# A change to a kernel

A Trainium2 kernel in raw Bass. Each change is traced through the code before it is run; then its result is given, and at the end why.

## The inputs

The reference program's inputs, by name, type and shape:

~~~text
x: float32 [64, 32, 256]
ctx_512: float32 [64, 257, 64]
L0_xattn_Wq: float32 [256, 256]
L0_xattn_Wkv_expand: float32 [512, 64]
L0_xattn_Wout: float32 [256, 256]
L0_attn_g_norm: float32 [256]
L0_attn_Wq: float32 [256, 2048]
L0_attn_Wkv: float32 [256, 256]
L0_attn_Wout: float32 [2048, 256]
L0_attn_g_out: float32 [256]
L0_ffn_Wr: float32 [16, 256]
L0_ffn_br: float32 [16]
L0_ffn_W1: float32 [1024, 256]
L0_ffn_W2: float32 [256, 1024]
L1_xattn_Wq: float32 [2048, 256]
L1_xattn_w_kc_q: float32 [16, 128, 192]
L1_xattn_w_kc_kv: float32 [16, 128, 64]
L1_xattn_W_qr: float32 [16, 192, 64]
L1_xattn_W_kr: float32 [16, 64, 64]
L1_xattn_Wo: float32 [256, 2048]
L1_attn_Wq: float32 [16, 256, 16]
L1_attn_bq: float32 [16, 16]
L1_attn_Wk: float32 [4, 256, 16]
L1_attn_bk: float32 [4, 16]
L1_attn_Wv: float32 [4, 256, 16]
L1_attn_bv: float32 [4, 16]
L1_ffn_router_w: float32 [256, 8]
L1_ffn_gate_w: float32 [8, 256, 512]
L1_ffn_up_w: float32 [8, 256, 512]
L1_ffn_down_w: float32 [8, 512, 256]
~~~

## The kernel

This version passes the check below. Parts that the changes do not touch are left out, as marked.

~~~python
# ... lines 1 to 6 stand in the diff
U32 = mybir.dt.uint32
ALU = mybir.AluOpType
ACT = mybir.ActivationFunctionType
X_AXIS = mybir.AxisListType.X
P = 128
BATCH, SEQ, DIM = 64, 32, 256
KEYS, CTX = 257, 64
TOKENS = BATCH * SEQ
TILES = TOKENS // P
TB = P // SEQ
KC = DIM // P
HEADS = 16
HD = DIM // HEADS
GROUPS = 4
PER = HEADS // GROUPS
# ... lines 22 to 27 left out
C_QMASK = 128
# ... lines 29 to 36 left out
C_SEL = 608
# ... lines 38 to 45 left out
class Link:
    def __init__(self, engine, semaphore, per):
        self.engine, self.semaphore, self.per = engine, semaphore, per
# ... lines 49 to 57 left out
def run_steps(engine, step, first, last, full_from, full_to, unroll=2, tiles=TILES):
    def alone(i):
        step(i, i % 2, lambda d: 0 <= i + d < tiles)
    for i in range(first, full_from):
        alone(i)
    count = (full_to - full_from + 1) // unroll * unroll
    with engine.Fori(full_from, full_from + count - unroll + 1, unroll) as r:
        for k in range(unroll):
            step(r + k if k else r, (full_from + k) % 2, lambda d: True)
    for i in range(full_from + count, last + 1):
        alone(i)
def row(tensor, t):
    return tensor[:, bass.ds(t, 1), :].rearrange("p a n -> p (a n)")
class Moments:
    LAST_LINKS = 12
    MANY_LINKS = 14
    def __init__(self, nc, sb, consts):
        self.nc, self.consts = nc, consts
        self.stats = sb("row_stats", [P, TILES, 6])
        self.carrier = sb("carrier", [P, 1])
        self.moments = sb("moments", [P, TILES, 2])
        self.work = sb("moments_work", [P, 8 * TILES])
        self.factors = self.work[:, 7 * TILES:8 * TILES]
# ... lines 81 to 84 left out
    def roots(self, engine, semaphore, eps, scale=1.0, tiles=range(TILES), x=None, fresh=None):
# ... lines 86 to 118 left out
class RowNorm:
    LINKS = 12
    def __init__(self, nc, sb, name, consts, eps):
        self.nc = nc
        self.eps = consts[:, C_LN + eps:C_LN + eps + 1]
        self.stats = sb(name + "_stats", [P, 6])
        self.carrier = sb(name + "_carrier", [P, 1])
        self.moments = sb(name + "_moments", [P, 2])
        self.work = sb(name + "_work", [P, 8])
        self.root = Root(nc, self.work)
# ... lines 129 to 136 left out
class Root:
    LINKS = 9
    MAGIC = 0x5F3759DF
    def __init__(self, nc, work, n=1, columns=None):
        columns = range(n) if columns is None else columns
        self.nc, self.n = nc, len(columns)
        self.links = self.LINKS if self.n == 1 else self.LINKS + 3
        self.v, self.guess, self.y0, self.a, self.y1, self.y2, self.b, self.y3 = (
            work[:, k * n + columns.start:k * n + columns.stop] for k in range(8))
# ... lines 146 to 163 left out
def wait_count(engine, semaphore, count):
    if not isinstance(count, int) or count > 0:
        engine.wait_ge(semaphore, count)
def small_attention(nc, name, scope, moments, x_sb, consts, ident, ident16, causal16, made, loaded, cross, w,
                    ctx32=None, beside=None, front=None):
    sb, pb, sem = scope(name)
# ... lines 170 to 174 left out
    xnT = [sb(f"xnT{u}", [P, KC, P]) for u in range(2)]
# ... lines 176 to 181 left out
    v_stage = [nc.dram_tensor(f"{name}_v_stage{u}", (P, own, block_w), F32, kind="Internal").ap() for u in range(2)]
# ... lines 183 to 190 left out
    ps_T, ps_q, ps_pT, ps_o = pb("ps_T"), pb("ps_q"), pb("ps_pT"), pb("ps_o")
# ... lines 192 to 197 left out
    blank, xn_ready, turned, xnT_ready = sem("blank"), sem("xn_ready"), sem("turned"), sem("xnT_ready")
# ... lines 199 to 204 left out
    o_turned, oT_ready, out_made, x_ready = (sem(n) for n in ("o_turned", "oT_ready", "out_made", "x_ready"))
    stats_taken = sem("stats_taken")
    dve_roots, dve_rest, dve_next, taken, dve_s1, dve_s2 = (sem(n) for n in ("dve_roots", "dve_rest", "dve_next", "taken", "dve_s1", "dve_s2"))
    with nc.Block() as block:
        @block.sync
        def _(sp):
            if cross:
                front.sync(sp)
            sp.wait_ge(blank, 4)
            for t in range(TILES):
                u = t % 2
                sp.wait_ge(v_ready, t + 1)
                wait_count(sp, v_in[u], 64 * (t // 2))
                sp.dma_start(v_stage[u], v_rows[u][:, :, :, :].rearrange("p r g d -> p r (g d)")).then_inc(v_staged, 16)
                sp.wait_ge(v_staged, 16 * t + 16)
                wait_count(sp, o_made, t - 1)
                for r in range(PER):
                    sp.dma_start(v_blocks[u][SEQ * r:SEQ * r + SEQ, :, r, :, :].rearrange("k b g d -> k b (g d)"),
                                 v_stage[u][:, r % own, :].rearrange("(b k) n -> k b n", b=TB)).then_inc(v_in[u], 16)
        @block.gpsimd
        def _(pool):
            def normalise(t):
                if t == TILES - 1:
                    pool.wait_ge(dve_roots, Moments.LAST_LINKS)
                wait_count(pool, turned, t)
                nc.gpsimd.tensor_scalar(xn[:, :], x_sb[:, t, :], moments.moments[:, t, 0:1], moments.factors[:, t:t + 1],
                                        ALU.subtract, ALU.mult).then_inc(xn_ready, 1)
# ... lines 232 to 254 left out
        def _(pe):
            for s, n in made:
                pe.wait_ge(s, n)
            def keep_busy(products):
                for n in range(products):
                    nc.tensor.matmul(ps_o[:, 0:DIM], ident, consts[:, 0:DIM], start=True, stop=True)
# ... lines 261 to 263 left out
            def turn(t):
                pe.wait_ge(xn_ready, t + 1)
                if not cross:
                    wait_count(pe, q1_ready, t)
                for c in range(KC):
                    last = nc.tensor.transpose(ps_T[:, c * P:(c + 1) * P], xn[:, c * P:(c + 1) * P], ident)
                last.then_inc(turned, 1)
# ... lines 271 to 297 left out
            def scores(t):
# ... lines 299 to 308 left out
                for m in range(KC):
                    for b in range(TB):
                        for p in range(2):
                            half = slice(64 * p, 64 * p + 64)
                            rows = slice(b * SEQ, (b + 1) * SEQ)
# ... lines 314 to 349 left out
            def step(i, u, live):
# ... lines 351 to 379 left out
        def _(act):
# ... lines 381 to 383 left out
            def turned_out(t, u):
                act.wait_ge(turned, t + 1)
                last = nc.scalar.copy(xnT[u][:, :, :], ps_T[:, 0:DIM].rearrange("p (c t) -> p c t", c=KC))
                if cross:
                    last = nc.scalar.copy(ctxT[u][:, :], row(ctx32, t))
                last.then_inc(xnT_ready, 1)
# ... lines 390 to 407 left out
            def outs_out(t):
                act.wait_ge(o_turned, t + 1)
                nc.scalar.copy(oT[:, :, :], ps_oT.rearrange("p (c t) -> p c t", c=KC)).then_inc(oT_ready, 1)
# ... lines 411 to 413 left out
            if cross:
                act.wait_ge(front.got_ctx[0], 32)
# ... lines 416 to 425 left out
            def step(i, u, live):
                if cross and isinstance(i, int) and i == 1:
                    act.wait_ge(front.got_ctx[1], 32)
# ... lines 429 to 444 left out
        def _(dve):
            s1, s2 = Link(dve, dve_s1, 1), Link(dve, dve_s2, 1)
            if cross:
                front.statistics(dve, 0)
                dve.wait_ge(front.stats_taken, 1)
# ... lines 450 to 458 left out
            def queries_out(t):
                dve.wait_ge(q_made, t + 1)
                mask = consts[:, C_QMASK:C_QMASK + PER]
# ... lines 462 to 470 left out
            def values_out(t, u):
                dve.wait_ge(kv_made, t + 1)
                wait_count(dve, v_staged, 16 * (t - 1))
                nc.vector.tensor_tensor(v_rows[u][:, 0, :, 0:HD], ps_v[0].rearrange("p (g d) -> p g d", g=GROUPS),
                                        w["bv"][:, :].rearrange("p (g d) -> p g d", g=GROUPS), ALU.add).then_inc(v_ready, 1)
            def outs_ready(t):
# ... lines 477 to 480 left out
                wait_count(dve, o_turned if cross else x_ready, t)
                nc.vector.tensor_tensor(outs[:, :, :], o_view[:, :, 0:HD], inverse[:, :].unsqueeze(2).to_broadcast([P, HEADS, HD]),
                                        ALU.mult).then_inc(o_ready, 1)
            def residual(t):
                if cross:
                    dve.wait_ge(out_made, t + 1)
                    nc.vector.tensor_tensor(row(x_sb, t), row(x_sb, t), ps_out, ALU.add).then_inc(x_ready, 1)
                dve.wait_ge(x_ready, t + 1)
# ... lines 489 to 507 left out
            def normalise(t):
                wait_count(dve, turned, t)
                moments.apply(t, row(x_sb, t), xn[:, :]).then_inc(xn_ready, 1)
            def step(i, u, live):
# ... lines 512 to 518 left out
                if live(2) and cross:
                    normalise(i + 2)
                    if isinstance(i, int) and i == -2:
                        front.casts()
                    elif isinstance(i, int) and i < 2:
                        front.statistics(dve, i + 2)
# ... lines 525 to 529 left out
                    softmax_rest(i)
                if live(1):
                    if cross:
                        queries_out(i + 1)
                    else:
# ... lines 535 to 542 stand in the diff
                if not cross and isinstance(i, int) and i == TILES:
                    dve.wait_ge(xn_ready, TILES)
                    dve.wait_ge(taken, 2)
# ... lines 546 to 555 stand in the diff
        self.made16, self.stats_taken = sem("made16"), sem("stats_taken")
    def sync(self, sp):
        d = self.d
        x = d["x"].rearrange("(c p) n -> p c n", p=P)
        ctx = d["ctx32"].rearrange("c (t k) -> c t k", t=TILES)
        halves = (slice(0, CTX), slice(CTX, 2 * CTX))
# ... lines 562 to 566 left out
        sp.dma_start(self.a_q[:, :, :], d["a_wq"].rearrange("(c p) n -> p c n", p=P)).then_inc(self.got_a, 16)
        for half in halves:
            sp.dma_start(self.a_kv[half, 0, :], d["a_wkv"]).then_inc(self.got_a, 16)
        for half in halves:
            sp.dma_start(self.ctx32[half, 0:X_PART, :], ctx[:, 0:X_PART, :]).then_inc(self.got_ctx[0], 16)
# ... lines 572 to 574 left out
        sp.dma_start(self.a_o[:, :, :], d["a_wo"].rearrange("(c p) n -> p c n", p=P)).then_inc(self.got_late, 16)
        for half in halves:
            sp.dma_start(self.ctx32[half, X_PART:TILES, :], ctx[:, X_PART:TILES, :]).then_inc(self.got_ctx[1], 16)
        sp.dma_start(self.consts[:, C_LOWER:C_ALL], d["consts"][:, C_LOWER:C_ALL]).then_inc(self.got_tables, 16)
    def statistics(self, dve, n):
        dve.wait_ge(self.got_x[n], 16)
        for t in range(n * X_PART, (n + 1) * X_PART):
            last = self.moments.take(t, self.x_sb[:, t, :])
        last.then_inc(self.stats_taken, 1)
    def casts(self):
        v = self.nc.vector
# ... lines 586 to 594 stand in the diff
    xnT = [sb(f"xnT{u}", [P, KC, P]) for u in range(2)]
    qT = sb("qT", [P, TB, GROUPS, PER * SEQ])
    qT_squared = sb("qT_squared", [P, TB, GROUPS, PER * SEQ])
    ones = sb("ones", [P, SEQ])
    k_squared = sb("k_squared", [P, DH])
# ... lines 600 to 621 left out
    ps_q = [pb("ps_q0"), pb("ps_q1")]
    ps_o = [pb(f"ps_o{b}") for b in range(TB)]
    ps_scores, ps_norms, ps_T = ps_o[0:3]
    ps_out, ps_kv = pb("ps_out"), pb("ps_kv")
# ... lines 626 to 628 left out
    names = ("xn_ready turned xnT_ready ones_ready k_made v_made k_sum_ready v_ready k_normed k_turned kT_ready q_made q_ready "
             "squares_ready scores_made scores_out scaled_ready exps_ready probs_ready o_made oT_ready out_made x_ready "
             "dve_roots dve_next taken dve_begun dve_chain dve_tail dve_out").split()
    s = {n: sem(n) for n in names}
    with nc.Block() as block:
        @block.tensor
        def _(pe):
            for semaphore, n in loaded:
                pe.wait_ge(semaphore, n)
            def queries(t, u, g):
                if g == 0:
                    pe.wait_ge(s["xnT_ready"], t + 1)
# ... lines 641 to 647 left out
            def turn(t):
                pe.wait_ge(s["xn_ready"], t + 1)
                for c in range(KC):
                    last = nc.tensor.transpose(ps_T[:, c * P:(c + 1) * P], xn[:, c * P:(c + 1) * P], ident)
                last.then_inc(s["turned"], 1)
# ... lines 653 to 667 left out
            def scores(t):
                pe.wait_ge(s["kT_ready"], t + 1)
                pe.wait_ge(s["q_ready"], 4 * t + 4)
                for b in range(TB):
                    rows = slice(b * SEQ, (b + 1) * SEQ)
# ... lines 673 to 675 left out
                for b in range(TB):
                    rows = slice(b * SEQ, (b + 1) * SEQ)
# ... lines 678 to 680 left out
            def weigh(t, u):
                pe.wait_ge(s["probs_ready"], t + 1)
                for b in range(TB):
                    rows = slice(SEQ * b, SEQ * (b + 1))
                    nc.tensor.matmul(ps_o[b][:, :], v[u][rows, :], probsT[rows, :], start=True, stop=True).then_inc(s["o_made"], 1)
            def finish(t, heads=range(HEADS)):
                if heads[0] == 0:
                    wait_count(pe, s["x_ready"], of_tile(t, t, t - 1))
# ... lines 689 to 693 left out
                if heads[-1] == HEADS - 1:
                    last.then_inc(s["out_made"], 1)
            def keep_busy(products, bank=ps_out):
                for n in range(products):
                    nc.tensor.matmul(bank[:, :], ident, consts[:, 0:512], start=True, stop=True)
            keep_busy(1)
            pe.wait_ge(s["ones_ready"], 1)
            def step(i, u, live):
# ... lines 702 to 710 left out
                if live(2):
                    pe.wait_ge(s["xnT_ready"], i + 3)
# ... lines 713 to 734 left out
        def _(act):
# ... lines 736 to 744 left out
            def turned_out(t, u):
                act.wait_ge(s["turned"], t + 1)
                nc.scalar.copy(xnT[u][:, :, :], ps_T[:, 0:DIM].rearrange("p (c t) -> p c t", c=KC)).then_inc(s["xnT_ready"], 1)
# ... lines 748 to 754 left out
            def outputs_out(t, b):
                act.wait_ge(s["o_made"], 4 * t + b + 1)
                nc.scalar.copy(of_tile(t, oT, oT_last)[:, :, b, :], ps_o[b][:, :].rearrange("p (h q) -> p h q", h=HEADS)).then_inc(s["oT_ready"], 1)
# ... lines 758 to 760 left out
            def step(i, u, live):
# ... lines 762 to 790 left out
        def _(dve):
# ... lines 792 to 798 left out
            for semaphore, n in loaded:
                dve.wait_ge(semaphore, n)
            def normalise(t):
                wait_count(dve, s["turned"], t)
                moments.apply(t, row(x_sb, t), xn[:, :]).then_inc(s["xn_ready"], 1)
            def out_statistics(t):
                dve.wait_ge(s["out_made"], t + 1)
# ... lines 806 to 845 left out
            def residual(t):
# ... lines 847 to 849 left out
                nc.vector.scalar_tensor_tensor(out=row(x_sb, t), in0=out_scaled[:, :], scalar=root.y3[:, of_out:of_out + 1],
                                               in1=row(x_sb, t), op0=ALU.mult, op1=ALU.add).then_inc(s["x_ready"], 1)
                out_link.end()
                dve.wait_ge(s["x_ready"], t + 1)
# ... lines 854 to 857 left out
            def step(i, u, live):
                if live(2):
                    normalise(i + 2)
# ... lines 861 to 873 left out
                    softmax_tail(i)
                if isinstance(i, int) and i == -1:
                    moments.roots(dve, s["dve_roots"], EPS_LN2, 1.0 + LN_EPS, LAST_TWO, x_sb)
                if isinstance(i, int) and i == TILES - 1:
                    dve.wait_ge(s["xn_ready"], TILES)
# ... lines 879 to 908 stand in the diff
                pe.wait_ge(semaphore, n)
            def turn(t):
                pe.wait_ge(s["xn_ready"], t + 1)
# ... lines 912 to 996 stand in the diff
                wait_count(dve, s["turned"], t)
                moments.apply(t, row(x_sb, t), xn[:, :]).then_inc(s["xn_ready"], 1)
            def choose(t):
                square = [P, blocks, blocks]
                dve.wait_ge(s["logits_made"], t + 1)
                router.tile(t)
                router(nc.vector.tensor_tensor(logits[:, :], ps_router[:, 0:blocks], br[:, :], ALU.add))
                own, other = logits[:, :].unsqueeze(2).to_broadcast(square), logits[:, :].unsqueeze(1).to_broadcast(square)
                nc.vector.tensor_tensor(above[:, :, :], other, own, ALU.is_gt)
                router(nc.vector.tensor_tensor(level[:, :, :], other, own, ALU.is_ge))
                router(nc.vector.tensor_tensor(tied[:, :, :], level[:, :, :],
# ... lines 1008 to 1019 stand in the diff
                nc.vector.tensor_tensor(row(x_sb, t), row(x_sb, t), ps_out[:, 0:DIM], ALU.add).then_inc(s["x_ready"], 1)
# ... lines 1021 to 1037 stand in the diff
def fold_weights(nc, name, scope, moments, consts, ident, loaded, raw, a_w, b_w, lastT, last_roped, early, tables_d, ctx_d):
    sb, pb, sem = scope(name)
    half, pairs, fours = HEADS // 2, HEADS // 2, HEADS // 4
    r1 = [sb(f"r1_{g}", [QC, 2, half * DC]) for g in range(2)]
    r2T = [sb(f"r2T_{g}", [P, fours, HK]) for g in range(2)]
    r2 = [sb(f"r2_{g}", [HK, half * DC]) for g in range(2)]
    aT = [sb(f"aT_{k}", [P, 2, DIM]) for k in range(fours)]
    last_cos = sb("last_cos", [BATCH, CTX])
    last_sin = sb("last_sin", [BATCH, CTX])
    last_twice = sb("last_twice", [BATCH, 2, CTX])
    ps = [pb(f"ps{n}") for n in range(8)]
# ... lines 1049 to 1053 left out
    s = {n: sem(n) for n in names}
    with nc.Block() as block:
        @block.gpsimd
        def _(pool):
            for semaphore, n in loaded:
                pool.wait_ge(semaphore, n)
            low, high = slice(0, CTX // 2), slice(CTX // 2, CTX)
            kv = raw["last"]
            cos = consts[0:BATCH, C_LASTCOS:C_LASTCOS + CTX]
            sin = consts[0:BATCH, C_LASTSIN:C_LASTSIN + CTX]
# ... lines 1064 to 1073 left out
        def _(sp):
            early.load_tables(sp, tables_d)
            for t in range(2):
                early.load_keys(sp, ctx_d, t, t)
            sp.wait_ge(s["last_ready"], 2)
            sp.dma_start(last_roped, last_twice[:, 0, :]).then_inc(s["stored"], 16)
            sp.wait_ge(s["stored"], 16)
        @block.tensor
        def _(pe):
            mm = nc.tensor.matmul
            for semaphore, n in loaded:
# ... lines 1085 to 1157 left out
        def _(dve):
# ... lines 1159 to 1176 left out
        def _(act):
# ... lines 1178 to 1198 left out
class RopedKeys:
    SLOTS = CTX // 8
    def __init__(self, nc, sem, wide, narrow):
        self.nc = nc
        wide = wide.rearrange("p c n -> p (c n)")
        narrow = narrow.rearrange("p c n -> p (c n)")
        row = self.SLOTS * CTX
        self.cos, self.sin = wide[:, 0:row], wide[:, row:2 * row]
        self.kv_raw = [wide[:, 2 * row:3 * row], wide[:, 3 * row:4 * row]]
        self.kv_cos, self.kv_sin = (narrow[:, n * row:(n + 1) * row].rearrange("p (j d) -> p j d", d=CTX) for n in range(2))
        self.kv_twice = narrow[:, 2 * row:4 * row].rearrange("p (j n d) -> p j n d", n=2, d=CTX)
        self.s = {n: sem(n) for n in "raw_in0 raw_in1 tables_in pool_products twice_ready".split()}
# ... lines 1211 to 1221 left out
    def multiply(self, pool, t, u, products_free):
# ... lines 1223 to 1226 left out
        half = self.SLOTS // 2
        raw, cos, sin = (tile.rearrange("p (j d) -> p j d", d=CTX) for tile in (self.kv_raw[u], self.cos, self.sin))
# ... lines 1229 to 1241 left out
def latent_attention(nc, name, scope, moments, x_sb, consts, ident, early, ctx_d, last_roped, a_w, b_w, lastT, background=None):
    sb, pb, sem = scope(name)
# ... lines 1244 to 1248 left out
    xnT = sb("xnT", [P, KC, P])
# ... lines 1250 to 1267 left out
    inverse_d = nc.dram_tensor(f"{name}_inverse_rows", (TB, 2, DIM), F32, kind="Internal").ap()
# ... lines 1269 to 1279 left out
    with nc.Block() as block:
        @block.sync
        def _(sp):
            def raw(t, u):
# ... lines 1284 to 1297 left out
            def step(t, u, live):
# ... lines 1299 to 1310 left out
        def _(pool):
# ... lines 1312 to 1315 left out
            half = early.SLOTS // 2
# ... lines 1317 to 1334 left out
            def step(t, u, live):
# ... lines 1336 to 1341 left out
        def _(pe):
            def turn(t):
                pe.wait_ge(s["xn_ready"], t + 1)
                for c in range(KC):
                    last = nc.tensor.transpose(ps_turn[:, c * P:(c + 1) * P], xn[:, c * P:(c + 1) * P], ident)
                last.then_inc(s["turned"], 1)
# ... lines 1348 to 1367 left out
            def last_key(t, u):
                if isinstance(t, int) and t == 0:
                    pe.wait_ge(s["blank"], 4)
                for b in range(TB):
                    for odd in range(2):
                        rows = slice(64 * odd, 64 * odd + 64)
# ... lines 1374 to 1380 left out
            def scores(t, u, g):
                for n in range(2):
                    for b in range(TB):
                        for odd in range(2):
                            rows = slice(64 * odd, 64 * odd + 64)
# ... lines 1386 to 1389 left out
            def weigh_slots(u, first):
                for j in range(first, first + 4):
                    for b in range(TB):
                        for odd in range(2):
                            rows = slice(SEQ * b, SEQ * b + SEQ)
# ... lines 1395 to 1397 left out
            def weigh_tail(u):
                for b in range(TB):
                    for odd in range(2):
                        rows = slice(SEQ * b, SEQ * b + SEQ)
# ... lines 1402 to 1404 left out
            def keep_busy(products):
                for n in range(products):
                    nc.tensor.matmul(ps_turn[:, :], ident, consts[:, 0:512], start=True, stop=True)
# ... lines 1408 to 1421 left out
            def step(t, u, live):
# ... lines 1423 to 1491 left out
            def turned_out(t):
                act.wait_ge(s["turned"], t + 1)
                nc.scalar.copy(xnT[:, :, :], ps_turn[:, 0:DIM].rearrange("p (c t) -> p c t", c=KC)).then_inc(s["xnT_ready"], 1)
# ... lines 1495 to 1529 left out
            def normalise(t):
                wait_count(dve, s["turned"], t)
                moments.apply(t, row(x_sb, t), xn[:, :]).then_inc(s["xn_ready"], 1)
# ... lines 1533 to 1629 left out
SLOTS = TILES + EXPERTS - 1
# ... lines 1631 to 1633 left out
def attention_and_experts(nc, name, scope, moments, x_sb, consts, ident, ident16, causal16, loaded, w, router_w, spare, room,
                          gate_w, up_w, down_w, load_pool, got_gates, got_f, out):
    sb, pb, sem = scope(name)
# ... lines 1637 to 1641 left out
    xnT = [sb(f"xnT{u}", [P, KC, P]) for u in range(2)]
# ... lines 1643 to 1648 left out
    v_stage = [nc.dram_tensor(f"{name}_v_stage{u}", (P, GROUPS * vd), F32, kind="Internal").ap() for u in range(2)]
# ... lines 1650 to 1685 left out
    ps_T, ps_q, ps_pT, ps_o = pb("ps_T"), pb("ps_q"), pb("ps_pT"), pb("ps_o")
# ... lines 1687 to 1692 left out
    ps_x, ps_h, ps_y = ps_T, ps_pT, ps_o
# ... lines 1694 to 1703 left out
    def rows(t, first=0, last=DIM):
# ... lines 1705 to 1714 left out
    with nc.Block() as block:
# ... lines 1716 to 1743 left out
            def normalise(t):
                if t == TILES - 1:
                    pool.wait_ge(s["dve_roots"], Moments.LAST_LINKS)
                wait_count(pool, s["turned"], t)
                g.tensor_scalar(xn[:, :], x_sb[:, t, :], moments.moments[:, t, 0:1], moments.factors[:, t:t + 1],
                                ALU.subtract, ALU.mult).then_inc(s["xn_ready"], 1)
# ... lines 1750 to 1812 left out
        def _(pe):
            mm = nc.tensor.matmul
            def keep_busy(products, bank):
                for n in range(products):
                    mm(bank, ident, consts[:, 0:512], start=True, stop=True)
# ... lines 1818 to 1820 left out
            def turn(t):
                pe.wait_ge(s["xn_ready"], t + 1)
                wait_count(pe, s["q1_ready"], t)
                for c in range(KC):
                    last = nc.tensor.transpose(ps_T[:, c * P:(c + 1) * P], xn[:, c * P:(c + 1) * P], ident)
                last.then_inc(s["turned"], 1)
# ... lines 1827 to 1841 left out
            def scores(t):
# ... lines 1843 to 1849 left out
                for m in range(KC):
                    for b in range(TB):
                        for p in range(2):
                            half = slice(64 * p, 64 * p + 64)
# ... lines 1854 to 1886 left out
            def route(t):
                pe.wait_ge(s["rowT_ready"], t + 1)
                if t == 0:
                    pe.wait_ge(s["centred"], 1)
                for c in range(KC):
                    last = mm(ps_logits[:, t * EXPERTS:(t + 1) * EXPERTS], rowT[t % 2][:, c, :], centred_w[:, c, :],
                              start=(c == 0), stop=(c == KC - 1))
                last.then_inc(s["logits_made"], 1)
            def step(i, u, live):
# ... lines 1896 to 1968 left out
            def down(j, expert):
                pe.wait_ge(s["hT_ready"], j + 1)
                wait_count(pe, s["y_ready"], j)
                for f in range(fc):
                    last = mm(ps_y[:, 0:DIM], hT[:, f, :], down_w[:, bass.ds(expert, 1), f, :].rearrange("p a n -> p (a n)"),
                              start=(f == 0), stop=(f == fc - 1))
                last.then_inc(s["y_made"], 1)
# ... lines 1976 to 1990 left out
        def _(act):
            nc.scalar.activation(tried[:, :], ident[:, 0:1], ACT.Exp)
            def turned_out(t, u):
                act.wait_ge(s["turned"], t + 1)
                nc.scalar.copy(xnT[u][:, :, :], ps_T[:, 0:DIM].rearrange("p (c t) -> p c t", c=KC)).then_inc(s["xnT_ready"], 1)
# ... lines 1996 to 2022 left out
            def step(i, u, live):
# ... lines 2024 to 2066 left out
        def _(dve):
# ... lines 2068 to 2116 left out
            def step(i, u, live):
# ... lines 2118 to 2135 left out
                if isinstance(i, int) and i == len(EARLY) + 2:
                    dve.wait_ge(s["o_ready"], len(EARLY) + 1)
                    dve.wait_ge(s["xn_ready"], len(EARLY))
                    moments.aggregate(EARLY).then_inc(s["early_stats"], 1)
                if isinstance(i, int) and i == TILES - 1:
                    dve.wait_ge(s["xn_ready"], TILES)
# ... lines 2142 to 2146 left out
            v.tensor_tensor(x_sb[:, TILES - 1, :], x_sb[:, TILES - 1, :], outs[:, :, :].rearrange("p h d -> p (h d)"), ALU.add)\
             .then_inc(s["x_ready"], 1)
# ... lines 2149 to 2155 left out
            dve.wait_ge(s["logits_made"], TILES)
# ... lines 2157 to 2204 left out
            v.tensor_scalar(slot_expert[:, :], slot_sum[:, :], float(EXPERTS - 1), None, ALU.min).then_inc(s["experts_ready"], 1)
# ... lines 2206 to 2209 left out
            v.tensor_scalar(token[:, :], token_sum[:, :], float(TOKENS), None, ALU.add).then_inc(s["token_ready"], 1)
            def slot_step(j, u, live):
# ... lines 2212 to 2214 left out
                if live(-1):
                    dve.wait_ge(s["h_turned"], j)
                    v.tensor_copy(hT[:, :, :], ps_h[:, :].rearrange("p (f t) -> p f t", f=fc)).then_inc(s["hT_ready"], 1)
# ... lines 2218 to 2221 left out
            run_steps(dve, slot_step, 0, SLOTS, 1, SLOTS - 1, 2, SLOTS)
def program(nc, d, out):
# ... lines 2224 to 2229 left out
    with outer:
        def scope(name, stack=outer):
            def sb(n, shape, dt=F32):
                return stack.enter_context(nc.sbuf_tensor(f"{name}_{n}", shape, dt))
            def pb(n, width=512, dt=F32):
                return stack.enter_context(nc.psum_tensor(f"{name}_{n}", [P, width], dt))
            def sem(n):
                semaphore = nc.alloc_semaphore(f"{name}_{n}")
# ... lines 2238 to 2240 left out
            return sb, pb, sem
        sb, pb, sem = scope("all")
        x_sb = sb("x", [P, TILES, DIM])
        consts = sb("consts", [P, C_ALL])
        ident16 = sb("ident16", [P, P], BF16)
        causal16 = sb("causal16", [P, HEADS * SEQ // 2], BF16)
        ident = consts[:, C_IDENT:C_IDENT + P]
        moments = Moments(nc, sb, consts)
        c_r = sb("c_r", [P, KC, 16])
# ... lines 2250 to 2256 stand in the diff
        lastT = sb("lastT", [P, BATCH + SEQ])
        last_roped = nc.dram_tensor("last_roped", (BATCH, CTX), F32, kind="Internal").ap()
        got_d = sem("got_d")
        e_q = sb("e_q", [P, KC, DIM])
        e_k = sb("e_k", [P, KC, DIM])
        e_v = sb("e_v", [P, KC, GROUPS * HD])
        e_bias = {n: sb(f"e_{n}", [P, KC]) for n in ("bq", "bk")}
        e_bias["bv"] = sb("e_bv", [P, GROUPS * HD])
        bv_row = nc.dram_tensor("bv_row", (1, GROUPS * HD), F32, kind="Internal").ap()
        bv_laid = sem("bv_laid")
        f_r = sb("f_r", [P, KC, EXPERTS])
        got_e = sem("got_e")
        got_gates, got_f = sem("got_gates"), sem("got_f")
        era1 = outer.enter_context(ExitStack())
        sb1, _, _ = scope("w", era1)
        a_q = sb1("a_q", [P, KC, DIM])
        a_kv = sb1("a_kv", [P, 1, 2 * DIM])
        a_o = sb1("a_o", [P, KC, DIM])
        ctx32 = sb1("ctx32", [P, TILES, P])
        b_q = sb1("b_q", [P, KC, HEADS * DH])
        b_kv = sb1("b_kv", [P, KC, 2 * DH])
        b_o = sb1("b_o", [P, HEADS, DIM])
        b_g = sb1("b_g", [P, KC])
        b_gout = sb1("b_gout", [P, DIM])
# ... lines 2281 to 2287 stand in the diff
            pool.dma_start(b_g[:, :], d["b_g"]).then_inc(got_bq, 16)
            pool.dma_start(b_kv[:, :, :], chunks(d["b_wkv"])).then_inc(got_bq, 16)
            for c in range(KC):
                pool.dma_start(b_q[:, c, :], d["b_wq"][c * P:(c + 1) * P, :]).then_inc(got_bq, 16)
            pool.wait_ge(got_bq, 64)
            pool.dma_start(b_o[:, :, :], chunks(d["b_wo"])).then_inc(got_b, 16)
            pool.dma_start(b_gout[:, :], d["b_gout"].partition_broadcast(P)).then_inc(got_b, 16)
            pool.dma_start(c_r[:, :, :], chunks(d["c_wr"])).then_inc(got_c, 16)
            pool.dma_start(c_br[:, :], d["c_br"].partition_broadcast(P)).then_inc(got_c, 16)
# ... lines 2297 to 2301 left out
            pool.dma_start(c_1[:, :, :], chunks(d["c_w1"])).then_inc(got_c, 16)
            pool.dma_start(c_2[:, :, :], chunks(d["c_w2"])).then_inc(got_c, 16)
        phase = ExitStack()
        with phase:
            small_attention(nc, "xattn0", lambda n: scope(n, phase), moments, x_sb, consts, ident, ident16[:, :], causal16[:, :],
                            [(front.got_first, 16)], [(front.got_a, 48)], True,
                            {"q": a_q, "k": a_kv[:, :, 0:DIM], "v": a_kv[:, :, DIM:2 * DIM], "o": a_o}, ctx32, load_and_scale, front)
        phase = ExitStack()
        with phase:
            shared_key_attention(nc, "attn0", lambda n: scope(n, phase), moments, x_sb, consts, ident, [(got_b, 32), (b_scaled, KC * (1 + HEADS * DH // SCALED))],
# ... lines 2312 to 2314 left out
        sb2, _, _ = scope("raw", era2)
        raw = {
            "q": sb2("q", [P, HEADS, DIM]),
            "cq": sb2("cq", [QC, 2, HEADS, HK]),
            "qr": sb2("qr", [DR, HEADS, DCQ]),
            "kr": sb2("kr", [DR, HEADS, DC]),
            "ckv": sb2("ckv", [HK, HEADS, DC]),
# ... lines 2322 to 2348 stand in the diff
            fold_weights(nc, "fold", lambda n: scope(n, phase), moments, consts, ident, [(got_d, 7 * 16)], raw,
                         d_a, d_b, lastT, last_roped, keys_early, d["consts"], d["ctx"])
        release_semaphores()
        era2.close()
        era3 = outer.enter_context(ExitStack())
        sb3, _, _ = scope("moe", era3)
        f_gate = sb3("gate", [P, EXPERTS, KC, INNER])
        def load_gates(sp):
            for e in range(EXPERTS):
                sp.dma_start(f_gate[:, e, :, :], chunks(d["f_gate"][e])).then_inc(got_gates, 16)
        def load_ups_and_downs(pool):
            for dst, src in ((f_up, d["f_up"]), (f_down, d["f_down"])):
                for e in range(EXPERTS):
                    pool.dma_start(dst[:, e, :, :], chunks(src[e])).then_inc(got_f, 16)
                    yield
        phase = ExitStack()
        with phase:
            latent_attention(nc, "xattn1", lambda n: scope(n, phase), moments, x_sb, consts, ident, keys_early, d["ctx"], last_roped,
                             d_a, d_b, lastT, load_gates)
        f_up = sb3("up", [P, EXPERTS, KC, INNER])
        f_down = sb3("down", [P, EXPERTS, INNER // P, DIM])
        phase = ExitStack()
        with phase:
            attention_and_experts(nc, "attn1", lambda n: scope(n, phase), moments, x_sb, consts, ident, ident16[:, :], causal16[:, :],
                                  [(got_e, 7 * 16)], {"q": e_q, "k": e_k, "v": e_v, **e_bias}, f_r,
                                  [wide[:, :, :].rearrange("p c n -> p (c n)") for wide in (c_1, c_2, d_a)], d_b[:, :, :].rearrange("p c n -> p (c n)"),
                                  f_gate, f_up, f_down, load_ups_and_downs, got_gates, got_f, out)
def _tables(np):
# ... lines 2377 to 2379 left out
    t[:, C_QMASK:C_QMASK + PER] = ((p // HD % PER)[:, None] == np.arange(PER)) * HD ** -0.5
# ... lines 2381 to 2400 left out
def kernel(**inputs):
# ... lines 2402 to 2406 left out
    ctx = a["ctx_512"]
# ... lines 2408 to 2451 left out
~~~

## The check

Each version is built for the chip and then run in the instruction-level simulator with its race detector on. The run must end, and the outputs must be finite and agree with the reference within bounds. A version can fail by a data race, a semaphore race, a deadlock, NaN or inf, wrong values, a read of memory that it has not written, or a refusal by the build. The simulator fills memory that was never written with NaN and refuses most reads of bytes that still belong to an earlier tile.

## Change 1, to the kernel above

~~~diff
--- before.py
+++ after.py
@@ -1,6 +1,7 @@
 import concourse.bass as bass
 from concourse import mybir
 from contextlib import ExitStack
+import itertools
 F32 = mybir.dt.float32
 BF16 = mybir.dt.bfloat16
 I32 = mybir.dt.int32
@@ -535,8 +536,6 @@
                         values_out(i + 1, 1 - u)
                 if live(-2) and not (cross and isinstance(i, int) and i == TILES):
                     residual(i - 2)
-                if cross and isinstance(i, int) and i == TILES + 1:
-                    front.selector(dve)
                 if cross and isinstance(i, int) and i == 1:
                     dve.wait_ge(front.stats_taken, 4)
                     moments.roots(dve, dve_rest, EPS_LN, 1.0, range(X_PART, TILES))
@@ -546,10 +545,10 @@
                     moments.roots(dve, dve_next, EPS_LN, 1.0, ALL_BUT_LAST)
             run_steps(dve, step, -2, TILES + 1, 2, TILES - 3)
 class Front:
-    def __init__(self, nc, sem, d, moments, x_sb, consts, a_q, a_kv, a_o, ctx32, sel16, ident16, causal16):
+    def __init__(self, nc, sem, d, moments, x_sb, consts, a_q, a_kv, a_o, ctx32, ident16, causal16):
         self.nc, self.d, self.moments, self.x_sb, self.consts = nc, d, moments, x_sb, consts
         self.a_q, self.a_kv, self.a_o, self.ctx32 = a_q, a_kv, a_o, ctx32
-        self.sel16, self.ident16, self.causal16 = sel16, ident16, causal16
+        self.ident16, self.causal16 = ident16, causal16
         self.got_first, self.got_a, self.got_late, self.got_tables = (sem(n) for n in ("got_first", "got_a", "got_late", "got_tables"))
         self.got_x = [sem(f"got_x{n}") for n in range(TILES // X_PART)]
         self.got_ctx = [sem(f"got_ctx{n}") for n in range(2)]
@@ -586,9 +585,6 @@
         v.tensor_copy(self.ident16[:, :], self.consts[:, C_IDENT:C_IDENT + P]).then_inc(self.made16, 1)
         v.tensor_copy(self.causal16[:, :].rearrange("p (h k) -> p h k", h=HEADS // 2),
                       self.consts[:, C_CAUSAL:C_CAUSAL + SEQ].unsqueeze(1).to_broadcast([P, HEADS // 2, SEQ])).then_inc(self.made16, 1)
-    def selector(self, dve):
-        dve.wait_ge(self.got_tables, 16)
-        self.nc.vector.tensor_copy(self.sel16[:, :], self.consts[0:16, C_SEL:C_SEL + 1024]).then_inc(self.made16, 1)
 def shared_key_attention(nc, name, scope, moments, x_sb, consts, ident, loaded, wq, wkv, wo, g_out):
     sb, pb, sem = scope(name)
     xn = sb("xn", [P, DIM])
@@ -879,30 +875,46 @@
                     dve.wait_ge(s["taken"], 1)
                     moments.roots(dve, s["dve_next"], EPS_LN, 1.0, ALL_BUT_TWO)
             run_steps(dve, step, -2, TILES + 1, 2, TILES - 3)
-def block_routed_ffn(nc, name, scope, moments, x_sb, consts, ident, loaded, wr, br, w1, w2, sel16, background=None):
+def block_routed_ffn(nc, name, scope, moments, x_sb, consts, ident, loaded, wr, br, w1, w2, background=None):
     sb, pb, sem = scope(name)
     blocks, top_k, chunks = 16, 4, 8
     xn = sb("xn", [P, DIM])
-    xnT = sb("xnT", [P, KC, P])
+    xnT = [sb(f"xnT{u}", [P, KC, P]) for u in range(2)]
     logits = sb("logits", [P, blocks])
     above = sb("above", [P, blocks, blocks])
     level = sb("level", [P, blocks, blocks])
     tied = sb("tied", [P, blocks, blocks])
     beaten = sb("beaten", [P, blocks, blocks])
     rank = sb("rank", [P, blocks])
-    mask = sb("mask", [P, blocks])
-    maskT = sb("maskT", [blocks, P], BF16)
+    mask, maskT = sb("mask", [P, SEQ]), sb("maskT", [P, SEQ])
+    mask_rows = [nc.dram_tensor(f"{name}_mask_rows{u}", (blocks, P), F32, kind="Internal").ap() for u in range(2)]
+    spread = [sb(f"spread{u}", [P, chunks, P]) for u in range(2)]
     hidden = [sb(f"hidden{u}", [P, chunks, P]) for u in range(2)]
     masked = [sb(f"masked{u}", [P, chunks, P]) for u in range(2)]
     ps_T, ps_router, ps_out = pb("ps_T"), pb("ps_router"), pb("ps_out")
     ps_h = [pb("ps_h0"), pb("ps_h1")]
-    ps_mask = pb("ps_mask", 1024)
-    names = ("xn_ready turned xnT_ready logits_made mask_ready mask_turned maskT_ready h_made h_ready spread masked_ready "
+    names = ("xn_ready turned xnT_ready logits_made mask_ready maskT_ready mask_out spread0 spread1 h_made h_ready masked_ready "
              "out_made x_ready dve_roots dve_router").split()
     s = {n: sem(n) for n in names}
     with nc.Block() as block:
-        if background:
-            block.sync(background)
+        @block.gpsimd
+        def _(pool):
+            for t, _ in zip(itertools.count(), background(pool)):
+                if t < TILES:
+                    pool.wait_ge(s["xn_ready"], t + 1)
+        @block.sync
+        def _(sp):
+            for t in range(TILES):
+                u = t % 2
+                sp.wait_ge(s["maskT_ready"], t + 1)
+                wait_count(sp, s[f"spread{u}"], 32 * (t // 2))
+                for b in range(TB):
+                    sp.dma_start(mask_rows[u][:, b * SEQ:(b + 1) * SEQ], maskT[b * SEQ:b * SEQ + blocks, :]).then_inc(s["mask_out"], 16)
+                sp.wait_ge(s["mask_out"], 64 * t + 64)
+                wait_count(sp, s["masked_ready"], t - 1)
+                rows = mask_rows[u].rearrange("(f h) n -> h f n", h=2)
+                for h in range(2):
+                    sp.dma_start(spread[u][64 * h:64 * h + 64, :, :], rows[h].partition_broadcast(64)).then_inc(s[f"spread{u}"], 16)
         @block.tensor
         def _(pe):
             for semaphore, n in loaded:
@@ -912,85 +924,64 @@
                 for c in range(KC):
                     last = nc.tensor.transpose(ps_T[:, c * P:(c + 1) * P], xn[:, c * P:(c + 1) * P], ident)
                 last.then_inc(s["turned"], 1)
-            def route(t):
+            def route(t, u):
                 pe.wait_ge(s["xnT_ready"], t + 1)
+                wait_count(pe, s["mask_ready"], t)
                 for c in range(KC):
-                    last = nc.tensor.matmul(ps_router[:, 0:blocks], xnT[:, c, :], wr[:, c, :], start=(c == 0), stop=(c == KC - 1))
+                    last = nc.tensor.matmul(ps_router[:, 0:blocks], xnT[u][:, c, :], wr[:, c, :], start=(c == 0), stop=(c == KC - 1))
                 last.then_inc(s["logits_made"], 1)
-            def turn_mask(t):
-                pe.wait_ge(s["mask_ready"], t + 1)
-                nc.tensor.transpose(ps_router[0:blocks, P:2 * P], mask[:, :], ident).then_inc(s["mask_turned"], 1)
-            def up(t):
+            def up(t, u):
                 for half in range(2):
                     wait_count(pe, s["h_ready"], 2 * t + half - 1)
                     for j in range(chunks // 2):
                         f = half * chunks // 2 + j
                         for c in range(KC):
-                            last = nc.tensor.matmul(ps_h[half][:, j * P:(j + 1) * P], w1[:, c, f * P:(f + 1) * P], xnT[:, c, :],
+                            last = nc.tensor.matmul(ps_h[half][:, j * P:(j + 1) * P], w1[:, c, f * P:(f + 1) * P], xnT[u][:, c, :],
                                                     start=(c == 0), stop=(c == KC - 1))
                     last.then_inc(s["h_made"], 1)
-            def spread(t):
-                pe.wait_ge(s["maskT_ready"], t + 1)
-                wait_count(pe, s["masked_ready"], t)
+            def down(t, u):
+                pe.wait_ge(s["masked_ready"], t + 1)
+                wait_count(pe, s["x_ready"], t)
                 for f in range(chunks):
-                    last = nc.tensor.matmul(ps_mask[:, f * P:(f + 1) * P], sel16[:, f * P:(f + 1) * P], maskT[:, :],
-                                            start=True, stop=True)
-                last.then_inc(s["spread"], 1)
-            def down(t, u, half):
-                if half == 0:
-                    pe.wait_ge(s["masked_ready"], t + 1)
-                    wait_count(pe, s["x_ready"], t)
-                for f in range(half * chunks // 2, (half + 1) * chunks // 2):
                     last = nc.tensor.matmul(ps_out[:, 0:DIM], masked[u][:, f, :], w2[:, f, :], start=(f == 0), stop=(f == chunks - 1))
-                if half == 1:
-                    last.then_inc(s["out_made"], 1)
+                last.then_inc(s["out_made"], 1)
             def step(i, u, live):
                 if isinstance(i, int) and i == TILES:
-                    keep_busy(2, ps_h[0])
-                if live(0):
-                    up(i)
-                if live(1):
-                    turn(i + 1)
+                    keep_busy(2, ps_T)
+                if live(0):
+                    up(i, u)
+                if live(2):
+                    turn(i + 2)
                 if live(-1):
-                    down(i - 1, 1 - u, 0)
-                if live(0):
-                    turn_mask(i)
-                if live(-1):
-                    down(i - 1, 1 - u, 1)
-                if live(0):
-                    spread(i)
-                if live(1):
-                    route(i + 1)
+                    down(i - 1, 1 - u)
+                if live(2):
+                    route(i + 2, u)
             def keep_busy(products, bank=ps_out):
                 for n in range(products):
                     nc.tensor.matmul(bank[:, :], ident, consts[:, 0:512], start=True, stop=True)
             keep_busy(1)
-            run_steps(pe, step, -1, TILES, 2, TILES - 2)
+            run_steps(pe, step, -2, TILES, 2, TILES - 3)
         @block.scalar
         def _(act):
-            def maskT_out(t):
-                act.wait_ge(s["mask_turned"], t + 1)
-                nc.scalar.copy(maskT[:, :], ps_router[0:blocks, P:2 * P]).then_inc(s["maskT_ready"], 1)
             def gelu(t, u):
                 for half in range(2):
                     act.wait_ge(s["h_made"], 2 * t + half + 1)
                     n = chunks // 2
                     nc.scalar.activation(hidden[u][:, half * n:(half + 1) * n, :], ps_h[half][:, :].rearrange("p (f t) -> p f t", f=n),
                                          ACT.Gelu).then_inc(s["h_ready"], 1)
-            def turned_out(t):
+            def turned_out(t, u):
                 act.wait_ge(s["turned"], t + 1)
-                nc.scalar.copy(xnT[:, :, :], ps_T[:, 0:DIM].rearrange("p (c t) -> p c t", c=KC)).then_inc(s["xnT_ready"], 1)
+                nc.scalar.copy(xnT[u][:, :, :], ps_T[:, 0:DIM].rearrange("p (c t) -> p c t", c=KC)).then_inc(s["xnT_ready"], 1)
             def step(i, u, live):
                 if live(0):
                     gelu(i, u)
-                if live(1):
-                    turned_out(i + 1)
-                if live(0):
-                    maskT_out(i)
-            run_steps(act, step, -1, TILES - 1, 2, TILES - 2)
+                if live(2):
+                    turned_out(i + 2, u)
+            run_steps(act, step, -2, TILES - 1, 2, TILES - 3)
         @block.vector
         def _(dve):
             router = Link(dve, s["dve_router"], 5)
+            nc.vector.memset(mask[:, :], 0.0)
             for semaphore, n in loaded:
                 dve.wait_ge(semaphore, n)
             def normalise(t):
@@ -1008,12 +999,15 @@
                                                consts[:, C_LOWER:C_LOWER + 256].rearrange("p (i j) -> p i j", i=blocks), ALU.mult))
                 router(nc.vector.tensor_tensor(beaten[:, :, :], above[:, :, :], tied[:, :, :], ALU.max))
                 router(nc.vector.reduce_sum(rank[:, :], beaten[:, :, :], axis=X_AXIS))
-                nc.vector.tensor_scalar(mask[:, :], rank[:, :], float(top_k), None, ALU.is_lt).then_inc(s["mask_ready"], 1)
+                nc.vector.tensor_scalar(mask[:, 0:blocks], rank[:, :], float(top_k), None, ALU.is_lt).then_inc(s["mask_ready"], 1)
                 router.end()
+                dve.wait_ge(s["mask_ready"], t + 1)
+                wait_count(dve, s["mask_out"], 64 * t)
+                nc.vector.transpose(maskT[:, :], mask[:, :]).then_inc(s["maskT_ready"], 1)
             def apply_mask(t, u):
                 dve.wait_ge(s["h_ready"], 2 * t + 2)
-                dve.wait_ge(s["spread"], t + 1)
-                nc.vector.tensor_tensor(masked[u][:, :, :].rearrange("p f t -> p (f t)"), ps_mask[:, :],
+                dve.wait_ge(s[f"spread{u}"], 16 * t + 32 - 16 * u)
+                nc.vector.tensor_tensor(masked[u][:, :, :].rearrange("p f t -> p (f t)"), spread[u][:, :, :].rearrange("p f t -> p (f t)"),
                                         hidden[u][:, :, :].rearrange("p f t -> p (f t)"), ALU.mult).then_inc(s["masked_ready"], 1)
             def residual(t):
                 dve.wait_ge(s["out_made"], t + 1)
@@ -1021,17 +1015,17 @@
                 dve.wait_ge(s["x_ready"], t + 1)
                 moments.take(t, row(x_sb, t))
             def step(i, u, live):
+                if live(0):
+                    apply_mask(i, u)
+                if live(3):
+                    normalise(i + 3)
                 if live(-1):
                     residual(i - 1)
-                if live(0):
-                    apply_mask(i, u)
                 if live(2):
-                    normalise(i + 2)
-                if live(1):
-                    choose(i + 1)
+                    choose(i + 2)
                 if isinstance(i, int) and i == -1:
                     moments.roots(dve, s["dve_roots"], EPS_LN, 1.0, LAST_TWO, x_sb)
-            run_steps(dve, step, -2, TILES, 2, TILES - 3)
+            run_steps(dve, step, -3, TILES, 2, TILES - 4)
 SCALED = 256
 DC, DCQ, DR, HK = 64, 192, 64, 128
 QC = DCQ // 2
@@ -2250,7 +2244,6 @@
         c_br = sb("c_br", [P, 16])
         c_1 = sb("c_1", [P, KC, 1024])
         c_2 = sb("c_2", [P, 8, DIM])
-        sel16 = sb("sel16", [16, 1024], BF16)
         got_c = sem("got_c")
         d_a = sb("d_a", [P, KC, HEADS * DC])
         d_b = sb("d_b", [P, HEADS // 2, DIM])
@@ -2281,7 +2274,7 @@
         got_bq, got_b, b_scaled = sem("got_bq"), sem("got_b"), sem("b_scaled")
         def chunks(ap):
             return ap.rearrange("(c p) n -> p c n", p=P)
-        front = Front(nc, sem, d, moments, x_sb, consts, a_q, a_kv, a_o, ctx32, sel16, ident16, causal16)
+        front = Front(nc, sem, d, moments, x_sb, consts, a_q, a_kv, a_o, ctx32, ident16, causal16)
         def load_and_scale(pool):
             pool.wait_ge(front.got_ctx[1], 32)
             pool.wait_ge(front.got_tables, 16)
@@ -2322,27 +2315,38 @@
             "o": sb2("o", [HK, HEADS, DIM]),
             "last": sb2("last", [BATCH, CTX]),
         }
-        def load_d(sp):
-            sp.dma_start(raw["qr"][:, :, :], d["d_wqr"]).then_inc(got_d, 16)
-            sp.dma_start(raw["kr"][:, :, :], d["d_wkr"]).then_inc(got_d, 16)
-            sp.dma_start(raw["cq"][:, :, :, :], d["d_wcq"].rearrange("(j q) h k -> q j h k", j=2)).then_inc(got_d, 16)
-            sp.dma_start(raw["ckv"][:, :, :], d["d_wckv"]).then_inc(got_d, 16)
-            sp.dma_start(raw["o"][:, :, :], chunks(d["d_wo"])).then_inc(got_d, 16)
-            sp.dma_start(raw["q"][:, :, :], chunks(d["d_wq"])).then_inc(got_d, 16)
-            sp.dma_start(raw["last"][:, :], d["ctx"][:, (KEYS - 1) * CTX:]).then_inc(got_d, 16)
+        def load_d(pool):
+            pool.dma_start(raw["qr"][:, :, :], d["d_wqr"]).then_inc(got_d, 16)
+            yield
+            pool.dma_start(raw["kr"][:, :, :], d["d_wkr"]).then_inc(got_d, 16)
+            yield
+            pool.dma_start(raw["cq"][:, :, :, :], d["d_wcq"].rearrange("(j q) h k -> q j h k", j=2)).then_inc(got_d, 16)
+            yield
+            pool.dma_start(raw["ckv"][:, :, :], d["d_wckv"]).then_inc(got_d, 16)
+            yield
+            pool.dma_start(raw["o"][:, :, :], chunks(d["d_wo"])).then_inc(got_d, 16)
+            yield
+            pool.dma_start(raw["q"][:, :, :], chunks(d["d_wq"])).then_inc(got_d, 16)
+            yield
+            pool.dma_start(raw["last"][:, :], d["ctx"][:, (KEYS - 1) * CTX:]).then_inc(got_d, 16)
+            yield
             for dst, src in ((e_q, d["e_wq"]), (e_k, d["e_wk"]), (e_v, d["e_wv"]), (f_r, d["f_wr"])):
-                sp.dma_start(dst[:, :, :], chunks(src)).then_inc(got_e, 16)
+                pool.dma_start(dst[:, :, :], chunks(src)).then_inc(got_e, 16)
+                yield
             for n in ("bq", "bk"):
-                sp.dma_start(e_bias[n][:, :], d[f"e_{n}"]).then_inc(got_e, 16)
+                pool.dma_start(e_bias[n][:, :], d[f"e_{n}"]).then_inc(got_e, 16)
+                yield
+            yield
             for c in range(KC):
-                sp.dma_start(bv_row[:, c * 2 * HD:(c + 1) * 2 * HD].rearrange("a (h d) -> (a h) d", h=2),
+                pool.dma_start(bv_row[:, c * 2 * HD:(c + 1) * 2 * HD].rearrange("a (h d) -> (a h) d", h=2),
                              d["e_bv"][:, c].rearrange("(h r d) -> r h d", h=2, r=PER)[0], allow_slow_non_contiguous=True).then_inc(bv_laid, 16)
-            sp.wait_ge(bv_laid, 32)
-            sp.dma_start(e_bias["bv"][:, :], bv_row.partition_broadcast(P)).then_inc(got_e, 16)
+            pool.wait_ge(bv_laid, 32)
+            yield
+            pool.dma_start(e_bias["bv"][:, :], bv_row.partition_broadcast(P)).then_inc(got_e, 16)
         phase = ExitStack()
         with phase:
             block_routed_ffn(nc, "ffn0", lambda n: scope(n, phase), moments, x_sb, consts, ident, [(got_c, 64)],
-                             c_r, c_br, c_1, c_2, sel16, load_d)
+                             c_r, c_br, c_1, c_2, load_d)
         keys_early = RopedKeys(nc, lambda n: sem(f"keys_{n}"), c_1[:, :, :], c_2[:, :, :])
         phase = ExitStack()
         with phase:
~~~

### Trace

1. Hunks in order.
- `import itertools` is added; `front.selector(dve)`, `sel16` and the third `made16` increment go, and with them a DVE wait on `got_tables`.
- `block_routed_ffn`: `xnT` becomes two tiles; `mask`/`maskT` become [128, 32] F32; new DRAM `mask_rows[2]` (16, 128) and SBUF `spread[2]` [128, 8, 128]; `ps_mask` goes; semaphores `mask_out`, `spread0`, `spread1` arrive, `mask_turned` and `spread` go.
- Pool runs `background(pool)`; SP carries the mask through DRAM.
- PE, ACT and DVE steps are re-ordered one tile deeper; the mask is turned on DVE.
- `load_d` becomes a generator on Pool.

2. Does the removed `got_tables` wait leave DVE reading `consts[:, C_LOWER:...]` before it lands? `load_and_scale` on Pool opens with `pool.wait_ge(front.got_tables, 16)`, and `b_scaled` is in the `loaded` list of `attn0`, where DVE runs `dve.wait_ge(semaphore, n)` over that list. The table is therefore ordered before `ffn0`. No printed wait needs `made16` at 3.

3. Step ranges. PE runs -2 to 16, loop 2 to 13, so `live(2)` reaches tile 15 and `live(-1)` starts at 1. ACT runs -2 to 15 with the same loop. DVE: full_to is 12, count is 11//2*2 = 10, loop 2 to 11, normalise reaches 14; steps 12 to 16 run alone. Parity: -2%2 = 0 and -3%2 = 1, and `route(i + 2, u)` and `turned_out(i + 2, u)` keep the parity of i.

4. Can `turned_out(i+2)` overwrite `xnT[u]` under `up(i)`? PE issues `up(i)` before `turn(i+2)`, and ACT waits `turned` at i+3. The Trainium skill's TensorE page says matmuls complete in program order, so those reads are over. `ps_T`: `turn(i+2)` follows `route(i+1)`, which waited `xnT_ready` i+2, so ACT has emptied the bank. At i = 16 `keep_busy(2, ps_T)` follows `route(15)`, which waited 16. Closed.

5. `ps_router`: `route(t)` waits `mask_ready` t; that increment follows the logits addition of tile t-1 through the router chain. `ps_h[half]` keeps its `h_ready` 2t+half-1 wait. `ps_out`: `down(t)` waits `x_ready` t. Five one-bank tiles remain.

6. Deadlock, middle trip i = 5. PE: `up(5)`, `turn(7)` (xn_ready 8, DVE step 4), `down(4)` (masked 5, DVE step 4; x_ready 4, `residual(3)` at step 4), `route(7)` (xnT_ready 8; mask_ready 7, `choose(6)` at step 4). DVE: `apply_mask(5)` needs h_ready 12, from `up(5)`, and the spread of tile 5; `normalise(8)` needs turned 8, from `turn(7)`; `residual(4)` needs out_made 5; `choose(7)` needs logits 8 and mask_out 448, tiles 0 to 6. SP for tile 6 first finishes tile 5, which needs masked_ready 4, met at DVE step 3. First trip: DVE -3 normalises tile 0, PE -2 turns and routes it, ACT -2 empties it, DVE -2 normalises 1 and chooses 0. Last: DVE 16 runs `residual(15)` after PE step 16's `down(15)`. No cycle.

7. Semaphore counts. `spread{u}` gains 32 per tile of its parity. The DVE wait `16 * t + 32 - 16 * u` gives t=0: 32, t=1: 32, t=2: 64, t=3: 64, t=15: 256. Could two tiles fill one count? Tile t's broadcasts follow both `32 * (t // 2)` and masked_ready t-1, so tile t-2 has landed and been consumed. `mask_out` gains 64 per tile and SP waits 64t+64 before the next tile's writes. Each wait asks for everything outstanding.

8. Buffers around SP. `mask_rows[u]` is rewritten after `spread{u}` reaches 32*(t//2), so tile t-2's broadcasts have read it. DRAM write then read is separated by `mask_out`. `spread[u]` is rewritten after masked_ready t-1, covering tiles to t-2. `maskT` is rewritten by `choose(t)` after mask_out 64t. All closed by those waits.

9. `hidden[u]`: `gelu(i)` follows `up(i)`, which follows `down(i-2)` on PE, which waited masked_ready i-1. `masked[u]`: `apply_mask(5)` now precedes `residual(4)`, so the last output seen is out_made 4 from `residual(3)`; that covers `down(3)`, the last reader of slot 1. Exactly enough.

10. `mask` on DVE. The memset writes all 32 columns, so columns 16 to 31 are initialised before the transpose. Is it visible? Waits on later DVE increments in the router chain, then `mask_ready` t+1, precede the read, and the Vector queue is strict FIFO. The next `mask` write follows the prior transpose with a full router chain between. Closed.

11. Values. A 32×32-block transpose gives maskT[32b+e, q] = mask[32b+q, e]; DMAs take rows 32b to 32b+15 into columns 32b to 32b+31, giving mask_rows[e, token]. The view "(f h) n -> h f n" puts expert block 2f+h on partitions 64h to 64h+63, chunk f. Hidden unit f*128+p lies in block 2f+p//64 for 64-wide blocks of 1024. They match. The VectorE page describes the transpose as exactly these independent 32×32 blocks, SBUF to SBUF.

12. Pool. `zip` takes a count, then advances the generator. Yields: 7+4+2+1+1 = 15, t = 0 to 14, each waiting xn_ready up to 15; the last advance issues the final `got_e` DMA. `got_d` reaches 7*16 and `got_e` (4+2+1)*16, the totals awaited. `bv_laid` 32 is waited before the broadcast. All are plain SWDGE copies. Pool waits only on DVE and its DMAs, and nothing in this block waits on Pool.

13. Statistics: `normalise` now reaches tile 2 before the `LAST_TWO` roots at i = -1; tiles 14 and 15 are normalised at steps 11 and 12. Tiles 0 to 13 got their roots in `attn0` through `ALL_BUT_TWO`.

14. Space: `spread` adds 8 KiB and `xnT` 1 KiB per partition; `sel16` returns 2 KiB. The printed large tiles (raw about 68, outer weights about 36, x 16, hidden, masked and spread 24) leave a wide margin.

15. Riskiest is the DRAM round trip reusing `spread[u]` against `apply_mask`; `wait_count(sp, s["masked_ready"], t - 1)` and the per-parity `spread{u}` waits close it. No fault was met; the forecast is that the kernel passes.

Verdict before the run: it passes the check (chance of passing: 86 in 100).

### Result

The version passed the check. It also gave the right result on a Trainium2 chip.

## Why change 1 passed

A near version failed with a data race:

~~~text
PsumBankConflict: PSUM bank conflict (core 0): PE WRITE(ffn0_ps_h0) and the earlier Activation READ(ffn0_ps_h0) both use PSUM bank 3, partitions 0-31, and nothing orders them: the earlier instruction is Activation instruction #448 and engine PE is only synchronized with Activation instructions through #447.
Prior Instruction I-3159 : ACT Activation wait:S[ffn0_h_made]>=31 out=[dt.float32@ffn0_hidden1_set:[[1024, 128], [1, 512]]] in=[dt.float32@ffn0_ps_h0_set:[[512, 128], [1, 512]], 0, 1, 0] func=ActivationFunctionType.Gelu  update:S[ffn0_h_ready]++1
[cut]
~~~

From that version to this one:

~~~diff
--- before.py
+++ after.py
@@ -948,5 +948,5 @@
             def step(i, u, live):
                 if isinstance(i, int) and i == TILES:
-                    keep_busy(2, ps_h[0])
+                    keep_busy(2, ps_T)
                 if live(0):
                     up(i, u)
~~~

The easiest place to break is the PE filler at `i == TILES`, now `keep_busy(2, ps_T)`. `ps_T` was last read by `turned_out(15)`, which raises `xnT_ready` to 16. `route(15)`, at PE step 13, waits for that count, so at step 16 the bank is free.

The near version differs only in that line, with `ps_h[0]`. Its message names the Activation read of `ffn0_ps_h0` that waits `h_made` >= 31: tile 15, half 0, whose completion is the 31st `h_ready`. PE's last waits do not reach it: `up(15)` asks `h_ready` 29 and 30, and `down(14)` asks `masked_ready` 15, which rests on `h_ready` 30. The message agrees: PE is synchronized through #447, the read is #448. The PE writer has no printed id; it is likely the filler's first product.

The kernel before the change also wrote `ps_h[0]` there. Its `spread(15)` waited `maskT_ready` 16, raised by ACT's `maskT_out(15)` after `gelu(15)`. The change moves that increment to DVE, so the cover goes.

The rule, from the message and the Trainium skill's PSUM page: two engines on one bank and quadrant need an ordering. The near version on a chip: not run.

The trace in hindsight. The forecast was right. Step 4 decided it: it took `keep_busy(2, ps_T)` at i = 16 and closed it with the `xnT_ready` 16 wait in `route(15)`. Recounted, there is a slip in step 2: `load_and_scale` opens with `pool.wait_ge(front.got_ctx[1], 32)`, and the `got_tables` wait is its second line, which leaves the step's conclusion unchanged. The counts in steps 3, 6, 7, 9 and 12 hold: ten looped DVE steps, `mask_out` 448, `spread` 256 at tile 15, fifteen yields.

Step 2 rested partly on left-out lines (where `b_scaled` is raised, the other readers of `made16`), and step 13 on the unprinted `LAST_TWO` and `ALL_BUT_TWO`. The pass settles both for the simulator, and the right result on the chip supports them there. Step 15 named the DRAM round trip as riskiest; the near version's run shows the filler's bank was a live risk too.

To carry over. When a change moves a PSUM evacuation or its semaphore to another engine, recheck every filler matmul at the pipeline's end: find the last reader of its bank and the wait by which PE has seen that reader finish.
